# A change to a kernel

A Trainium2 kernel in raw Bass. Each change is traced through the code before it is run; then its result is given, and at the end why.

## The inputs

From the reference program:

~~~python
kernel_name = 'mk_recurrent_d2_jaxref_r8_782e93'
~~~

The reference program's inputs, by name, type and shape:

~~~text
L0_attn_x: float32 [8, 512, 128]
L0_attn_Wq: float32 [128, 128]
L0_attn_bq: float32 [128]
L0_attn_Wk: float32 [128, 128]
L0_attn_bk: float32 [128]
L0_attn_Wv: float32 [128, 128]
L0_attn_bv: float32 [128]
L0_attn_Wf: float32 [128, 128]
L0_attn_bf: float32 [128]
L0_ffn_centroids: float32 [64, 128]
L0_ffn_expert_biases: float32 [64]
L0_ffn_Ws_up: float32 [128, 64]
L0_ffn_Ws_down: float32 [64, 128]
L0_ffn_W_up: float32 [64, 128, 64]
L0_ffn_W_down: float32 [64, 64, 128]
L1_attn_W: float32 [512, 128]
L1_attn_b: float32 [512]
L1_attn_ln_w: float32 [128]
L1_attn_ln_b: float32 [128]
L1_ffn_router_w: float32 [8, 128]
L1_ffn_w1: float32 [8, 128, 512]
L1_ffn_w2: float32 [8, 512, 128]
~~~

## The kernel

This version passes the check below. Parts that the changes do not touch are left out, as marked.

~~~python
import numpy as np
import concourse.bass as bass
from concourse import mybir
from contextlib import ExitStack
ALU = mybir.AluOpType
ACT = mybir.ActivationFunctionType
AX = mybir.AxisListType
F32 = mybir.dt.float32
BF16 = mybir.dt.bfloat16
I32 = mybir.dt.int32
F16 = mybir.dt.float16
P = 128
D = 128
BATCH, SEQ = 8, 512
NTOK = BATCH * SEQ
TOK = 512
TILES = TOK // P
PASSES = BATCH // 2
# ... lines 19 to 22 left out
SCALE = 8.0
LN_EPS = 1e-5
E0, K0 = 64, 8
E1, K1 = 8, 2
CAPACITY = int(1.25 * NTOK * K1 / E1) + 1
UNITS = 32
CT = 11
CR = -(-CAPACITY // CT)
PLACES = CT * CR
REC = D + 2 * E1
NOWHERE = 1 << 20
WS = 64.0
QS = 16.0
# ... lines 36 to 52 left out
    def first(self):
        return isinstance(self.i, int) and self.i == 0 and self.p == 0
# ... lines 55 to 60 left out
def passes(eng, body):
    body(0)
    with eng.Fori(1, PASSES - 1) as i:
        body(i)
    body(PASSES - 1)
def apart(eng):
    eng.nop(nofuse=True)
UPC = (1, 4)
# ... lines 69 to 75 stand in the diff
LAG = 4
CHUNK = 8
JOBS = 2 * UNITS // CHUNK
YS = WS * WS
RAWS = 4
class Ahead:
    def __init__(self, nc, ctx):
        def sb(name, shape, dt=F32):
            return ctx.enter_context(nc.sbuf_tensor("p_" + name, shape, dt))
        def sem(name):
            return ctx.enter_context(nc.semaphore("p_" + name))
        self.gates = sb("gates", [P, SLOTS * GROUP, TOK])
# ... lines 88 to 91 left out
        self.sT = sb("sT", [P, TOK])
# ... lines 93 to 97 left out
        self.gate_in = [sem(f"gate_in{k}") for k in range(SLOTS)]
# ... lines 99 to 108 left out
def chunk(j):
    layer = int(j > JOBS)
    k = j - layer * (JOBS + 1)
    return layer, k % 2, slice(k // 2 * CHUNK, k // 2 * CHUNK + CHUNK), k % RAWS, (layer * JOBS + k) // RAWS + 1
def load_chunk(sp, io, pre, j):
    layer, side, units, k, _ = chunk(j)
    src = io[("up", "down")[side] + str(layer)]
    sp.dma_start(pre.raw[:, k], src[:, units, :]).then_inc(pre.raw_in[k], 16)
# ... lines 117 to 124 left out
def split_weights(dve, pre, j):
    def lift(j, side, layer, src, part):
        high, low = ((pre.wuh, pre.wul), (pre.wdh, pre.wdl))[side]
        dve.tensor_scalar(high[layer][part], src, WS, None, ALU.mult).then_inc(pre.wsplit, 1)
# ... lines 129 to 136 left out
    layer, side, units, k, order = chunk(j)
    dve.wait_ge(pre.raw_in[k], 16 * order)
    lift(j + layer, side, layer, pre.raw[:, k], (slice(None), units, slice(None)))
def attention_phase(nc, io, scratch, ident, consts_ready, pre):
    with ExitStack() as ctx:
        def sb(name, shape, dt=F32):
            return ctx.enter_context(nc.sbuf_tensor(name, shape, dt))
        def sem(name):
            return ctx.enter_context(nc.semaphore(name))
# ... lines 146 to 156 left out
        stats = sb("a_stats", [P, TILES, 6])
        meanvar = sb("a_meanvar", [P, TILES, 2])
        rstd = sb("a_rstd", [P, TILES, 1])
        vareps = sb("a_vareps", [P, TILES, 1])
        cvareps = sb("a_cvareps", [P, 1])
        neghalf = sb("a_neghalf", [P, TILES])
        xnT = sb("a_xnT", [P, TOK])
# ... lines 164 to 184 left out
        cmv = sb("a_cmv", [P, 2])
        crstd = sb("a_crstd", [P, 1])
        cn = sb("a_cn", [P, D])
        cT = sb("a_cT", [P, TOK])
        sT, s_out = pre.sT, pre.s_out
# ... lines 190 to 207 left out
        ln_eps, c_eps = sem("a_ln_eps"), sem("a_c_eps")
        ln_stats, ln_aggr, ln_rstd = sem("a_ln_stats"), sem("a_ln_aggr"), sem("a_ln_rstd")
        xn_ready = sem("a_xn_ready")
        misc_full, misc_free = sem("a_misc_full"), sem("a_misc_free")
        first_part, split, xsplit = sem("a_first_part"), sem("a_split"), sem("a_xsplit")
        x_out = sem("a_x_out")
# ... lines 214 to 229 left out
        c_stats, c_aggr, c_rstd, cn_done = (sem(f"a_c_{n}") for n in ("stats", "aggr", "rstd", "norm"))
# ... lines 231 to 253 left out
        def slot(s, tau, kt):
# ... lines 255 to 271 left out
        def period(f):
            def body(i):
                for p in range(2):
                    for tau in range(TILES):
                        f(Stage(i, p), tau)
# ... lines 277 to 299 left out
        def _(sp):
# ... lines 301 to 401 left out
            def step(s, tau):
                n, m = s.next(), s.after_next()
                more, further = not s.last(), not s.ending()
# ... lines 405 to 438 left out
        def _(pool):
# ... lines 440 to 517 left out
            def step(s, tau):
                n, m, more, further = s.next(), s.after_next(), not s.last(), not s.ending()
# ... lines 520 to 544 left out
        def _(act):
# ... lines 546 to 588 left out
            def step(s, tau):
                for kt in range(KT):
                    for g in range(NG):
# ... lines 592 to 594 left out
                        act.activation(probs[:, kt % 2, g, :], score[:, g % 2, :], ACT.Exp,
                                       scale=SCALE / (QS * QS)
# ... lines 597 to 719 left out
        def _(dve):
# ... lines 721 to 809 left out
            def bias_rows():
# ... lines 811 to 823 left out
                for a in range(3):
                    r = slice(32 * a, 32 * a + 1)
                    for side in range(2):
                        dve.tensor_scalar(brows[r, side], bpart[a][r, side].unsqueeze(1).broadcast_to([1, TILES, D]),
                                          1.0, None, ALU.mult).then_inc(b_parts, 1)
            def scaled_weights():
                dve.wait_ge(qk_w_in, 32)
                for side, w in enumerate((wq, wk)):
                    dve.tensor_scalar(wscaled[side][:], w[:], QS, None, ALU.mult).then_inc(w_scaled, 1)
# ... lines 833 to 853 left out
            def step(s, tau):
                n, m, more, further = s.next(), s.after_next(), not s.last(), not s.ending()
# ... lines 856 to 891 left out
                        split_weights(dve, pre, (tau - 2) * KT + kt)
            passes(dve, period(step))
            split_weights(dve, pre, JOBS)
            last = Stage(PASSES - 1, 1)
# ... lines 896 to 908 stand in the diff
DVE_USES = [u for u in USES[0] if u in DVE_USES]
ACT_USES = [u for u in USES[0] if u in ACT_USES]
POOL_AT = {"rstd": 8, "crstd": 25}
SENT_AT = (27, 29, 31)
SENT_LATER = (1, 3, 5, 7, 9)
SENDS = len(SENT_AT) + len(SENT_LATER)
PER = {"unit": NQ, "gate": (2 * 16 * GROUPS // SLOTS, 0), "once": (1, 0), "prep": (1, 0),
       "st_in": (32, 0), "ep_in": (32, 0), "m_full": (len(USES[0]), 0), "x_out": (16, 0),
       "act_rel": (len(ACT_USES), 0), "dve_rel": (len(DVE_USES), 0), "dma": (16, 0),
       "tiles": (TILES, 0), "logits": (1, 0), "sent": (16 * SENDS, 0)}
class Turn(Stage):
    def __init__(self, layer, i, p):
        Stage.__init__(self, i, p)
        self.layer = layer
    def n(self, counter, k):
        return self.layer * BATCH * PER[counter][0] + self.at(PER[counter][self.layer], k)
    def half(self, counter, k):
        return self.layer * PASSES * PER[counter][0] + self.own(PER[counter][self.layer], k)
    def first(self):
        return self.layer == 0 and Stage.first(self)
# ... lines 929 to 932 left out
            return Turn(0, self.i, 1)
        return None if self.ending() else Turn(0, self.i + 1, 0)
    def after_next(self):
        return None if self.ending() else Turn(0, self.i + 1, self.p)
# ... lines 937 to 950 stand in the diff
            for q in range(NQ[0]):
                if unit:
                    unit(s, q)
                if not s.first():
# ... lines 955 to 965 stand in the diff
        def sb(name, shape, dt=F32):
            return ctx.enter_context(nc.sbuf_tensor("m_" + name, shape, dt))
        def sem(name):
            return ctx.enter_context(nc.semaphore("m_" + name))
        wuh, wul, wdh, wdl = pre.wuh, pre.wul, pre.wdh, pre.wdl
        xh, xl = [pre.xh, sb("xh1", [P, TOK], F16)], [pre.xl, sb("xl1", [P, TOK], F16)]
        gates, gate_in = pre.gates, pre.gate_in
        sT = [sb(f"sT{p}", [P, TOK]) for p in range(2)]
# ... lines 974 to 980 stand in the diff
        neghalf = sb("neghalf", [P, TILES, 1])
        stats, mv = sb("stats", [P, TILES, 6]), sb("mv", [P, TILES, 2])
        cstats, cmv = sb("cstats", [P, TILES, 6]), sb("cmv", [P, TILES, 2])
        vareps, rstd, cvareps, crstd = (sb(n, [P, TILES, 1]) for n in ("vareps", "rstd", "cvareps", "crstd"))
        rec = [sb(f"rec{p}", [P, TILES, REC]) for p in range(2)]
# ... lines 986 to 1000 stand in the diff
        hps = ctx.enter_context(nc.psum_tensor("m_h", [P, max(HBANKS), 512], F32))
        yps = ctx.enter_context(nc.psum_tensor("m_y", [P, 512], F32))
        mps = ctx.enter_context(nc.psum_tensor("m_m", [P, NBANKS + 1, 512], F32))
        def cell_of(first, width):
            return mps[:, ROUTER, TILES * first:TILES * (first + width)].rearrange("p (t e) -> p t e", t=TILES)
        lg, both = cell_of(0, E1), cell_of(E1, E1)
        equal, rated = ([cell_of(E1 * (2 + 2 * k + j), E1) for j in range(K1)] for k in range(2))
        others = sb("others", grid)[:]
        picks = sb("picks", [P, K1, TILES, E1])
        chosen = [picks[:, k] for k in range(K1)]
        weighed = [cell_of(7 * E1, E1), sb("weighed1", grid)[:]]
        best = [sb("best0", [P, TILES, 1])[:], cell_of(8 * E1, 1)]
        share = [cell_of((8 + k) * E1 + 1, 1) for k in range(K1)]
# ... lines 1014 to 1026 stand in the diff
        lg_full = sem("lg_full")
        ln_stats, ln_aggr, ln_eps, ln_rstd = (sem("ln_" + n) for n in ("stats", "aggr", "eps", "rstd"))
        xn_ready, xn_out = sem("xn_ready"), sem("xn_out")
        placing, sent = sem("placing"), [sem(f"sent{p}") for p in range(2)]
        gate_lin, scan_done = sem("gate_lin"), sem("scan_done")
        z_done, h_done = sem("z_done"), sem("h_done")
        c_stats, c_aggr, c_eps, c_rstd = (sem("c_" + n) for n in ("stats", "aggr", "eps", "rstd"))
# ... lines 1034 to 1040 stand in the diff
        PER.update(top=(TOPS, 0), shares=(SHARES, 0), counting=(COUNTS, 0), placing=(PLACING, 0))
        def bank(b, name):
            return mps[:, USES[b.layer].index(name) % NBANKS, :]
        JOB_AT = {(0, 0, 0, 8): 0, (0, 0, 0, 16): 1, (0, 0, 0, 24): 2, (0, 0, 1, 12): 3, (0, 1, 0, 12): 4,
                  (0, 1, 1, 12): 5, (0, 2, 0, 12): 6, (0, 2, 1, 12): 7}
        def job_at(s, q):
            return JOB_AT.get((s.layer, s.i, s.p, q)) if isinstance(s.i, int) else None
        block = ctx.enter_context(nc.Block())
        @block.sync
        def _(sp):
# ... lines 1051 to 1053 left out
            def load_ep(s):
                sp.dma_start(sT[s.p][:], scratch["s0"][:, s.tokens()]).then_inc(ep_in[s.p], 16)
                x_t = io["x"].rearrange("(n p) d -> p n d", p=P)
                sp.dma_start(xres[s.p][:], x_t[:, s.tiles(), :]).then_inc(ep_in[s.p], 16)
# ... lines 1058 to 1064 left out
            def unit(s, q):
                if q < UNITS and q % GROUP == GROUP - 1:
                    g = q // GROUP + SLOTS
                    to = s if g < GROUPS else s.following()
                    if to:
                        sp.wait_ge(mul_done, s.n("unit", q + 1))
# ... lines 1071 to 1073 left out
                if k is not None and k + RAWS < JOBS:
                    sp.wait_ge(wsplit, 2 * (JOBS + 1 + k) + 4)
                    load_chunk(sp, io, pre, JOBS + 1 + k + RAWS)
            def follow(b, q):
                nxt = b.after_next()
                if q == 0 and nxt:
                    sp.wait_ge(up_done, b.n("unit", NQ[b.layer]))
# ... lines 1081 to 1088 stand in the diff
                        load_ep(nxt)
                if q == 12:
                    sp.wait_ge(xn_ready, b.n("tiles", TILES))
                    apart(sp)
                    out_t = scratch["xn1"].rearrange("(n p) d -> p n d", p=P)
                    sp.dma_start(out_t[:, b.tiles(), :], rec[b.p][:, :, 0:D]).then_inc(xn_out, 16)
                if q == 32:
                    sp.wait_ge(act_rel, b.n("act_rel", ACT_USES.index("sR") + 1))
# ... lines 1097 to 1103 stand in the diff
            sp.wait_ge(xn_out, 16 * BATCH)
            sp.wait_ge(s_out, 16 * BATCH)
            for p in range(2):
                sp.wait_ge(sent[p], 16 * SENDS * PASSES)
        @block.gpsimd
        def _(pool):
            pool.memset(ones[:], 1.0).then_inc(cst, 1)
            pool.memset(earlier[:], 1.0).then_inc(cst, 1)
            pool.iota(token[:], [[P, NTOK // P]], base=0, channel_multiplier=1,
                      allow_small_or_imprecise_dtypes=True).then_inc(cst, 1)
            pool.wait_ge(cst, 2)
            pool.affine_select(out=earlier[:], in_=earlier[:], compare_op=ALU.is_ge, fill=0.0, base=-1,
# ... lines 1116 to 1126 stand in the diff
                    apart(pool)
                t, k = j // K1, j % K1
                to = bass.IndirectOffsetOnAxis(slot[b.p][:, TILES * k + t:TILES * k + t + 1], 0)
                pool.indirect_dma_start(scratch["slots"], to, rec[b.p][:, t, :], None,
                                        bounds_check=E1 * PLACES - 1, oob_is_err=False).then_inc(sent[b.p], 16)
            def further(b, q):
                if q in SENT_LATER:
                    send(b, len(SENT_AT) + SENT_LATER.index(q))
            def follow(b, q):
                if q in SENT_AT:
# ... lines 1137 to 1145 stand in the diff
            run_stages(pool, unit, follow, further=further)
            for q in range(NQ[0]):
                follow(LAST, q)
                further(LAST.back(), q)
            for q in SENT_LATER:
                further(LAST, q)
        @block.scalar
        def _(act):
            def high_part(s, q):
                k, r, r0 = s.place(q), RING[s.layer], rows(q)
# ... lines 1156 to 1162 stand in the diff
                h = hps[0:rows(q), k % HBANKS[s.layer], :]
                act.activation(h, h, ACT.Silu, scale=1.0 / WS).then_inc(silu_done, 1)
                if q:
                    high_part(s, q - 1)
                elif not s.first():
                    b = s.back()
                    high_part(b, NQ[b.layer] - 1)
            def follow(b, q):
# ... lines 1171 to 1179 stand in the diff
                        if not b.first():
                            act.wait_ge(shared_out, b.n("shares", 0))
                        act.activation(tgap[:], gap[:], ACT.Tanh, scale=0.5).then_inc(tgap_done, 1)
                        continue
                    act.wait_ge(m_full, b.n("m_full", USES[0].index(name) + 1))
                    src = bank(b, name)
                    if name == "xnT":
# ... lines 1187 to 1199 stand in the diff
                                           ).then_inc(act_rel, 1)
                    elif name == "sR":
                        if not b.first():
                            act.wait_ge(s_out, b.n("dma", 0))
                        act.activation(srow[:].rearrange("p t d -> p (t d)"), src, ACT.Copy).then_inc(act_rel, 1)
                    elif name == "nT":
                        act.activation(src, src, ACT.Tanh, scale=lnw[:], bias=lnb[:]).then_inc(h_done, 1)
            act.wait_ge(w_in, 16 * W_LOADS)
            act.activation(bgh[:, 0:3], bg[:, 0:3], ACT.Copy, scale=0.5).then_inc(bias_done, 1)
            act.activation(bgh[:, 3:4], bg[:, 3:4], ACT.Copy).then_inc(bias_done, 1)
            act.wait_ge(bias_done, 2)
            run_stages(act, unit, follow)
            high_part(LAST, NQ[0] - 1)
            for q in range(NQ[0]):
                follow(LAST, q)
        @block.tensor
# ... lines 1216 to 1222 stand in the diff
                    pe.wait_ge(wsplit, 2 * JOBS + 4)
                if q == 0 and not s.first():
                    pe.wait_ge(g_done, s.n("once", 0))
                pe.matmul(yps[:], wdh[n][0:r0, q, :], hidh[0:r0, r, :], start=(q == 0), stop=False)
                pe.matmul(yps[:], wdl[n][0:r0, q, :], hidh[0:r0, r, :], start=False, stop=False)
                pe.matmul(yps[:], wdh[n][0:r0, q, :], hidl[0:r0, r, :], start=False, stop=(q == NQ[n] - 1)
                          ).then_inc(dn_done, 1)
            def unit(s, q):
                n, k = s.layer, s.place(q) % HBANKS[s.layer]
                if q == 0:
                    pe.wait_ge(st_in[s.p], s.half("st_in", 32))
                if s.first() and q < UNITS and q % CHUNK == 0:
# ... lines 1235 to 1243 stand in the diff
                pe.matmul(dst, low, xh[s.p][:], start=False, stop=True).then_inc(up_done, 1)
                if q >= LAG:
                    down(s, q - LAG)
                elif not s.first():
                    b = s.back()
                    down(b, NQ[b.layer] - LAG + q)
            def bank_free(b, name):
                order = USES[0]
                k = order.index(name)
                same = [j for j in range(len(order)) if j % NBANKS == k % NBANKS]
                prev = k < NBANKS
# ... lines 1255 to 1261 stand in the diff
            def follow(b, q):
                if q == PE_AT["logits"]:
                    pe.wait_ge(act_rel, b.n("act_rel", ACT_USES.index("xnT") + 1))
                    if not b.first():
                        pe.wait_ge(dve_rel, b.n("dve_rel", 0))
                    for t in range(TILES):
                        op = pe.matmul(lg[:, t, :], xnT[:, t * P:t * P + P], rw[:], start=True, stop=True)
                    op.then_inc(lg_full, 1)
                for name in [u for u in USES[b.layer] if PE_AT[u] == q]:
                    dst = bank(b, name)
                    bank_free(b, name)
                    if name == "prodT":
                        pe.wait_ge(prod_done, b.n("once", 1))
                        for t in range(TILES):
                            op = pe.transpose(dst[:, t * P:t * P + P], prod[:, t * P:t * P + P], ident[:])
                    elif name == "xnT":
                        pe.wait_ge(xn_ready, b.n("tiles", TILES))
# ... lines 1279 to 1282 left out
                    elif name == "rank":
                        pe.wait_ge(shared_out, b.n("shares", SHARES))
# ... lines 1285 to 1293 left out
                    elif name == "cT":
                        pe.wait_ge(scan_done, b.n("prep", 1))
                        for t in range(TILES):
                            op = pe.transpose(dst[:, t * P:t * P + P], cell[:, t * P:t * P + P], ident[:])
                    elif name == "sR":
                        pe.wait_ge(dve_rel, b.n("dve_rel", DVE_USES.index("nT") + 1))
                        for t in range(TILES):
                            op = pe.transpose(dst[:, t * P:t * P + P], s1[:, t * P:t * P + P], ident[:])
                    elif name == "nT":
                        pe.wait_ge(dve_rel, b.n("dve_rel", DVE_USES.index("cT") + 1))
# ... lines 1304 to 1309 left out
            for k in range(LAG):
                down(LAST, NQ[0] - LAG + k)
            for q in range(NQ[0]):
                follow(LAST, q)
        @block.vector
        def _(dve):
            def unit(s, q):
                k, r, r0 = s.place(q), RING[s.layer], rows(q)
                dve.wait_ge(silu_done, s.n("unit", q + 1))
# ... lines 1319 to 1335 stand in the diff
                for name in steps_at(DVE_AT, q):
                    if name == "prod":
                        dve.wait_ge(g_done, b.n("once", 1))
# ... lines 1339 to 1383 stand in the diff
                        if not b.first():
                            dve.wait_ge(m_full, b.n("m_full", 0))
# ... lines 1386 to 1395 stand in the diff
                        if not b.first():
                            dve.wait_ge(c_rstd, b.n("prep", 0))
                        apart(dve)
                        for t in range(TILES):
                            dve.bn_stats(cstats[:, t, :], bank(b, "cT")[:, t * P:t * P + P]).then_inc(c_stats, 1)
                    elif name == "caggr":
                        dve.wait_ge(c_stats, b.n("tiles", TILES))
# ... lines 1403 to 1410 stand in the diff
                            dve.wait_ge(m_full, b.n("m_full", 0))
                        for t in range(TILES):
                            op = dve.tensor_scalar(cn[:, t, :], bank(b, "cT")[:, t * P:t * P + P], cmv[:, t, 0:1],
                                                   crstd[:, t, :], ALU.subtract, ALU.mult)
                        op.then_inc(dve_rel, 1)
                    elif name in ("top0", "top1"):
                        k = int(name[-1])
                        n = 6 * k
                        src = others if k else lg
                        if k:
                            dve.wait_ge(top, b.n("top", 6))
                        else:
                            dve.wait_ge(lg_full, b.n("logits", 1))
                        dve.tensor_reduce(best[k], src, AX.X, ALU.max).then_inc(top, 1)
                        dve.wait_ge(top, b.n("top", n + 1))
                        dve.tensor_tensor(equal[k], src, wide(best[k]), ALU.is_equal).then_inc(top, 1)
                        dve.wait_ge(top, b.n("top", n + 2))
                        dve.tensor_tensor(rated[k], equal[k], priority[:].broadcast_to(grid), ALU.mult
                                          ).then_inc(top, 1)
                        dve.wait_ge(top, b.n("top", n + 3))
                        dve.tensor_reduce(prior[k], rated[k], AX.X, ALU.max).then_inc(top, 1)
                        dve.wait_ge(top, b.n("top", n + 4))
# ... lines 1433 to 1438 stand in the diff
                        else:
                            dve.wait_ge(top, b.n("top", 5))
                            dve.scalar_tensor_tensor(others, chosen[0], -3.0e38, lg, ALU.mult, ALU.add
                                                     ).then_inc(top, 1)
                    elif name == "share":
                        dve.wait_ge(tgap_done, b.n("prep", 1))
                        for k, sign in enumerate((0.5, -0.5)):
                            dve.tensor_scalar(share[k], tgap[:], sign / YS, 0.5 / YS, ALU.mult, ALU.add
                                              ).then_inc(shared_out, 1)
                        for k in range(K1):
                            dve.wait_ge(shared_out, b.n("shares", 1 + 2 * k))
                            dve.tensor_tensor(weighed[k], chosen[k], wide(share[k]), ALU.mult
                                              ).then_inc(shared_out, 1)
                        dve.wait_ge(shared_out, b.n("shares", 4))
# ... lines 1453 to 1468 stand in the diff
                        dve.wait_ge(dve_rel, b.n("dve_rel", DVE_USES.index("rank") + 1))
                        dve.tensor_tensor(placed, ranked.unsqueeze(1).broadcast_to([P, K1, TILES, E1]), picks[:], ALU.mult
                                          ).then_inc(counting, 1)
                        dve.wait_ge(counting, b.n("counting", 1))
                        dve.tensor_reduce(place[:], placed, AX.X, ALU.add).then_inc(placing, 1)
# ... lines 1474 to 1480 stand in the diff
                        dve.wait_ge(counting, b.n("counting", 2))
                        dve.tensor_tensor(taken[:], taken[:], both[:, 0:1, :], ALU.add).then_inc(counting, 1)
            dve.memset(neghalf[:], -0.5).then_inc(dcst, 1)
            dve.memset(taken[:], 0.0).then_inc(dcst, 1)
            for e in range(E1):
# ... lines 1486 to 1492 stand in the diff
NB = len(BLOCKS)
FC = UPC[1]
ALL = E1 * NB
XLAG = 3
XBANKS = 4
XRING = 5
XBUFS = 3
PIECES = NTOK // (TILES * P)
PBUFS = 4
def expert_phase(nc, io, scratch, ident, pre):
    with ExitStack() as ctx:
        def sb(name, shape, dt=F32):
            return ctx.enter_context(nc.sbuf_tensor("e_" + name, shape, dt))
        def sem(name):
            return ctx.enter_context(nc.semaphore("e_" + name))
        def ps(name, shape):
            return ctx.enter_context(nc.psum_tensor("e_" + name, shape, F32))
# ... lines 1510 to 1512 left out
        hidh, hidl = sb("hidh", [P, XRING, 512], F16), sb("hidl", [P, XRING, 512], F16)
        yT = [sb(f"yT{k}", [P, 512]) for k in range(2)]
        yrow = [sb(f"yrow{k}", [CR, n, D]) for k, (_, n) in enumerate(BLOCKS)]
        kept = {n: sb(n, [P, PIECES, TILES * D]) for n in ("x1", "s1", "xn1")}
# ... lines 1517 to 1519 left out
        hps, yps = ps("h", [P, XBANKS, 512]), ps("y", [P, 2, 512])
# ... lines 1521 to 1523 left out
        up_done, silu_done, hi_done, lo_done, dn_done = (sem(n + "_done") for n in ("up", "silu", "hi", "lo", "dn"))
# ... lines 1525 to 1528 left out
        base_done, sum_full, g_done, scaled_done, added = (sem(n) for n in ("base", "sum", "g", "scaled", "added"))
# ... lines 1530 to 1540 left out
        def _(sp):
# ... lines 1542 to 1555 left out
            for b in range(NB):
                sp.wait_ge(put[b], put_by(b, E1))
# ... lines 1558 to 1591 left out
        def _(act):
# ... lines 1593 to 1622 left out
            for n in range(PIECES):
                act.wait_ge(sum_full, n + 1)
                bank = hps[:, n % XBANKS, :]
                act.activation(bank, bank, ACT.Silu).then_inc(g_done, 1)
        @block.tensor
        def _(pe):
# ... lines 1629 to 1678 left out
            for n in range(PIECES):
# ... lines 1680 to 1683 left out
                bank = hps[:, n % XBANKS, :]
# ... lines 1685 to 1688 left out
        def _(dve):
# ... lines 1690 to 1695 left out
            def result_rows(B):
# ... lines 1697 to 1700 left out
                share = rows_in[e % XBUFS][:, t0:t0 + nt, D + e:D + e + 1]
# ... lines 1702 to 1717 left out
            for n in range(PIECES):
# ... lines 1719 to 1721 left out
                bank = hps[:, n % XBANKS, :]
                dve.tensor_tensor(scaled[n % 2], bank, kept["s1"][:, n, :], ALU.mult).then_inc(scaled_done, 1)
# ... lines 1724 to 1726 left out
                dve.scalar_tensor_tensor(done[n % PBUFS], scaled[n % 2], 0.5, kept["x1"][:, n, :], ALU.mult, ALU.add
                                         ).then_inc(added, 1)
def build_program(nc, io):
    def dram(name, shape, dt=F32):
        return nc.dram_tensor("t_" + name, shape, dt, kind="Internal").ap()
# ... lines 1732 to 1754 left out
def kernel(**inputs):
# ... lines 1756 to 1778 left out
    io = {k: nc.dram_tensor(k, v.shape, mybir.dt.from_np(v.dtype), kind="ExternalInput").ap()
          for k, v in arrays.items()}
    io["out"] = nc.dram_tensor("out", [NTOK, D], F32, kind="ExternalOutput").ap()
# ... lines 1782 to 1784 left out
~~~

## The check

Each version is built for the chip and then run in the instruction-level simulator with its race detector on. The run must end, and the outputs must be finite and agree with the reference within bounds. A version can fail by a data race, a semaphore race, a deadlock, NaN or inf, wrong values, a read of memory that it has not written, or a refusal by the build. The simulator fills memory that was never written with NaN and refuses most reads of bytes that still belong to an earlier tile. The race detector takes semaphore waits and drains, with what follows from them, as order. Queue order serves between TensorE's matmuls and transposes, except in the row-tile case below; on another engine it does not order a compute instruction's write after an earlier compute instruction's read, whatever the distance. It also counts as data races, when nothing orders them, two engines on one PSUM bank and 32-partition quadrant, reads included; two matmuls from different row tiles of one tiling mode into one bank and quadrant; and two Pool instructions in which different Q7 cores both read or both write the same 16 partitions, the cores being counted from each operand's start partition. A wait on an engine's compute instruction covers its earlier compute instructions. Most reads of SBUF or PSUM bytes last written under another tensor's name are refused, padding included.

## Change 1, to the kernel above

~~~diff
--- before.py
+++ after.py
@@ -69,7 +69,7 @@
 GROUP = 2
 GROUPS = UNITS // GROUP
 SLOTS = E1 // GROUP
-HBANKS = (3, 4)
+HBANKS = (4, 4)
 NQ = (UNITS + 1, UNITS)
 SHARED = D // 2
 RING = (6, 8)
@@ -896,13 +896,14 @@
             for work in (context, denominators, context_stats, context_meanvar, context_vareps):
                 work(last, TILES - 1)
 USES = (["prodT", "xnT", "f", "i", "z", "o", "rank", "cT", "nT", "sR"], [])
-DVE_USES = ["prodT", "z", "rank", "cT", "nT"]
-ACT_USES = [u for u in USES[0] if u not in DVE_USES]
+DVE_USES = ["rank", "cT", "nT"]
+HELD = ["prodT", "f", "z"]
+ACT_USES = [u for u in USES[0] if u not in DVE_USES + HELD]
 NBANKS = 2
 ROUTER = NBANKS
 PE_AT = {"prodT": 6, "xnT": 13, "logits": 14, "f": 15, "i": 16, "z": 17, "o": 18, "rank": 22, "cT": 23,
          "nT": 29, "sR": 32}
-ACT_AT = {"g": 3, "xnT": 13, "f": 15, "i": 16, "z": 17, "o": 18, "share": 19, "nT": 29, "sR": 32}
+ACT_AT = {"g": 3, "x1": 7, "xnT": 13, "f": 15, "i": 16, "z": 17, "o": 18, "share": 19, "nT": 29, "sR": 32}
 DVE_AT = {"prod": 4, "xadd": 6, "stats": 7, "norm": 10, "top0": 15, "lin_f": 16, "top1": 18,
           "iz": 19, "scan": 20, "share": 21, "slots": 24, "cstats": 24, "caggr": 25, "cnorm": 27, "s1": 30}
 USES = (sorted(USES[0], key=lambda u: (PE_AT[u], USES[0].index(u))), USES[1])
@@ -937,14 +938,19 @@
     def second(self):
         return Stage.first(Turn(0, self.i, 1 - self.p)) and self.p == 1
     def place(self, q):
-        return self.p * NQ[self.layer] + q
+        return (2 * self.i + self.p) * NQ[self.layer] + q
     def tiles(self):
         return bass.ds(self.i * (2 * TILES) + self.p * TILES, TILES)
 def rows(q):
     return P if q < UNITS else SHARED
 def steps_at(table, q):
     return [k for k, v in table.items() if v == q]
-def run_stages(eng, unit, follow, written_out=False, further=None):
+DVE_LOW = (4, 10, 16, 22, 28)
+def low_count(u):
+    stage, q = divmod(u, NQ[0])
+    on_dve = stage * len(DVE_LOW) + sum(k <= q for k in DVE_LOW)
+    return (u + 1 - on_dve, on_dve)
+def run_stages(eng, unit, follow, further=None):
     def body(i):
         for p in range(2):
             s = Turn(0, i, p)
@@ -955,11 +961,8 @@
                     follow(s.back(), q)
                     if further and not s.second():
                         further(s.back().back(), q)
-    if written_out:
-        for i in range(PASSES):
-            body(i)
-    else:
-        passes(eng, body)
+    for i in range(PASSES):
+        body(i)
 LAST = Turn(0, PASSES - 1, 1)
 def mixture_phase(nc, io, scratch, ident, pre):
     with ExitStack() as ctx:
@@ -974,7 +977,7 @@
         xres = [sb(f"xres{p}", [P, TILES, D]) for p in range(2)]
         hid = sb("hid", [P, RING[0], TOK])
         hidh, hidl = sb("hidh", [P, RING[0], TOK], F16), sb("hidl", [P, RING[0], TOK], F16)
-        gT, prod = sb("gT", [P, TOK]), sb("prod", [P, TOK])
+        prod = sb("prod", [P, TOK])
         xnew = sb("xnew", [P, TILES, D])
         wg, bg, bgh = pre.wg, pre.bg, sb("bgh", [P, 4])
         lnw, lnb, rw = pre.lnw, pre.lnb, pre.rw
@@ -986,15 +989,14 @@
         slot = [sb(f"slot{p}", [P, K1 * TILES], I32) for p in range(2)]
         token = sb("token", [P, NTOK // P, 1])
         xnT, srow = sb("xnT", [P, TOK]), sb("srow", [P, TILES, D])
-        tg = {g: sb("tanh_" + g, [P, TOK]) for g in "fio"}
+        tg = {g: sb("tanh_" + g, [P, TOK]) for g in "io"}
         gate_f = sb("gate_f", [P, TOK])
-        iz, cell, s1 = (sb(n, [P, TOK]) for n in ("iz", "cell", "s1"))
+        cell, s1 = (sb(n, [P, TOK]) for n in ("cell", "s1"))
         cn = sb("cn", [P, TILES, D])
         grid = [P, TILES, E1]
         priority = sb("priority", [P, 1, E1])
         gap, tgap = sb("gap", [P, TILES, 1]), sb("tgap", [P, TILES, 1])
         over, place = sb("over", grid), sb("place", [P, K1, TILES])
-        start_of = sb("start_of", [P, K1, TILES])
         selh = sb("selh", grid, BF16)
         taken = sb("taken", [P, 1, E1], BF16)
         ones, earlier = sb("ones", [P, P], BF16), sb("earlier", [P, P], BF16)
@@ -1014,13 +1016,17 @@
         priors = sb("priors", [P, K1, TILES, 1])
         prior = [priors[:, k] for k in range(K1)]
         ranked = cell_of(10 * E1, E1)
+        second = cell_of(6 * E1, E1)
+        start_of = mps[:, ROUTER, 14 * E1 * TILES:14 * E1 * TILES + K1 * TILES].rearrange("p (k t) -> p k t", k=K1)
         placed = mps[:, ROUTER, 12 * E1 * TILES:(12 + K1) * E1 * TILES].rearrange("p (k t e) -> p k t e", k=K1, t=TILES)
         w_in, wsplit = pre.w_in, pre.wsplit
         cst, dcst = sem("cst"), sem("dcst")
         st_in = [pre.st_in, sem("st_in")]
         ep_in = [sem(f"ep_in{p}") for p in range(2)]
         up_done, dn_done = sem("up_done"), sem("dn_done")
-        silu_done, mul_done, hi_done, lo_done = (sem(n + "_done") for n in ("silu", "mul", "hi", "lo"))
+        silu_done, mul_done, hi_done = (sem(n + "_done") for n in ("silu", "mul", "hi"))
+        lo_done = (sem("pool_lo_done"), sem("dve_lo_done"))
+        x_added, x_kept, f_done, iz_done = (sem(n) for n in ("x_added", "x_kept", "f_done", "iz_done"))
         g_done, prod_done, x_out = sem("g_done"), sem("prod_done"), sem("x_out")
         m_full = sem("m_full")
         act_rel, dve_rel = sem("act_rel"), sem("dve_rel")
@@ -1034,7 +1040,7 @@
         bias_done, s_out = sem("bias_done"), sem("s_out")
         top, tgap_done, shared_out, counting = (sem(n) for n in ("top", "tgap", "shares", "counting"))
         W_LOADS = 5
-        TOPS = 6 + 5 + 1
+        TOPS = 6 + 5 + 2
         PLACING = 5
         SHARES = 2 + 2 + 1 + 1
         COUNTS = 3
@@ -1081,8 +1087,7 @@
                     apart(sp)
                     load(nxt)
                 if q == 7:
-                    sp.wait_ge(dve_rel, b.n("dve_rel", 1))
-                    apart(sp)
+                    sp.wait_ge(x_kept, b.n("once", 1))
                     out_t = scratch["x1"].rearrange("(n p) d -> p n d", p=P)
                     sp.dma_start(out_t[:, b.tiles(), :], xnew[:]).then_inc(x_out, 16)
                     if nxt:
@@ -1097,7 +1102,7 @@
                     apart(sp)
                     out_t = scratch["s1"].rearrange("(n p) d -> p n d", p=P)
                     sp.dma_start(out_t[:, b.tiles(), :], srow[:]).then_inc(s_out, 16)
-            run_stages(sp, unit, follow, written_out=True)
+            run_stages(sp, unit, follow)
             for q in range(NQ[0]):
                 follow(LAST, q)
             sp.wait_ge(x_out, 16 * BATCH)
@@ -1116,11 +1121,13 @@
                                pattern=[[1, P]], channel_multiplier=-1).then_inc(cst, 1)
             def unit(s, q):
                 k, r, r0 = s.place(q), RING[s.layer], rows(q)
+                if q in DVE_LOW:
+                    return
                 pool.wait_ge(hi_done, s.n("unit", q + 1))
                 if not (s.first() and q < min(RING)):
                     pool.wait_ge(dn_done, s.n("unit", q - min(RING) + 1))
                 pool.tensor_tensor(hidl[0:r0, k % r, :], hid[0:r0, k % r, :], hidh[0:r0, k % r, :],
-                                   ALU.subtract).then_inc(lo_done, 1)
+                                   ALU.subtract).then_inc(lo_done[0], 1)
             def send(b, j):
                 if j == 0:
                     pool.wait_ge(placing, b.n("placing", PLACING))
@@ -1137,9 +1144,13 @@
                     send(b, SENT_AT.index(q))
                 for name in steps_at(POOL_AT, q):
                     if name == "rstd":
+                        pool.wait_ge(ln_aggr, b.n("tiles", TILES))
+                        pool.tensor_scalar(vareps[:], mv[:, :, 1:2], LN_EPS, None, ALU.add).then_inc(ln_eps, 1)
                         pool.wait_ge(ln_eps, b.n("prep", 1))
                         pool.tensor_tensor(rstd[:], vareps[:], neghalf[:], ALU.pow).then_inc(ln_rstd, 1)
                     elif name == "crstd":
+                        pool.wait_ge(c_aggr, b.n("tiles", TILES))
+                        pool.tensor_scalar(cvareps[:], cmv[:, :, 1:2], 4 * LN_EPS, None, ALU.add).then_inc(c_eps, 1)
                         pool.wait_ge(c_eps, b.n("prep", 1))
                         pool.tensor_tensor(crstd[:], cvareps[:], neghalf[:], ALU.pow).then_inc(c_rstd, 1)
             pool.wait_ge(dcst, 2 + E1)
@@ -1156,7 +1167,8 @@
                 act.wait_ge(mul_done, s.n("unit", q + 1))
                 if not (s.first() and q < min(RING)):
                     act.wait_ge(dn_done, s.n("unit", q - min(RING) + 1))
-                act.activation(hidh[0:r0, k % r, :], hid[0:r0, k % r, :], ACT.Copy).then_inc(hi_done, 1)
+                gated = hps[:, k % HBANKS[0], :] if q in DVE_LOW else hid[0:r0, k % r, :]
+                act.activation(hidh[0:r0, k % r, :], gated, ACT.Copy).then_inc(hi_done, 1)
             def unit(s, q):
                 k = s.place(q)
                 act.wait_ge(up_done, s.n("unit", q + 1))
@@ -1171,9 +1183,13 @@
                 for name in steps_at(ACT_AT, q):
                     if name == "g":
                         act.wait_ge(dn_done, b.n("unit", NQ[b.layer]))
+                        act.activation(bank(b, "xnT"), yps[:], ACT.Silu, scale=1.0 / YS).then_inc(g_done, 1)
+                        continue
+                    if name == "x1":
+                        act.wait_ge(x_added, b.n("once", 1))
                         if not b.first():
-                            act.wait_ge(prod_done, b.n("once", 0))
-                        act.activation(gT[:], yps[:], ACT.Silu, scale=1.0 / YS).then_inc(g_done, 1)
+                            act.wait_ge(x_out, b.n("x_out", 0))
+                        act.activation(xnew[:].rearrange("p t d -> p (t d)"), bank(b, "prodT"), ACT.Copy).then_inc(x_kept, 1)
                         continue
                     if name == "share":
                         act.wait_ge(top, b.n("top", TOPS))
@@ -1187,13 +1203,13 @@
                         act.activation(xnT[:], src, ACT.Copy).then_inc(act_rel, 1)
                     elif name in "fizo":
                         w = "fioz".index(name)
-                        if not b.first():
-                            if name == "f":
-                                act.wait_ge(gate_lin, b.n("prep", 0))
-                            elif name in "io":
-                                reader = DVE_USES.index("z" if name == "i" else "nT") + 1
-                                act.wait_ge(dve_rel, b.n("dve_rel", reader - len(DVE_USES)))
-                        if name == "z":
+                        if not b.first() and name == "i":
+                            act.wait_ge(iz_done, b.n("once", 0))
+                        if not b.first() and name == "o":
+                            act.wait_ge(dve_rel, b.n("dve_rel", 0))
+                        if name == "f":
+                            act.activation(src, src, ACT.Tanh, scale=0.5, bias=bgh[:, w:w + 1]).then_inc(f_done, 1)
+                        elif name == "z":
                             act.activation(src, src, ACT.Tanh, bias=bgh[:, w:w + 1]).then_inc(z_done, 1)
                         else:
                             act.activation(tg[name][:], src, ACT.Tanh, scale=0.5, bias=bgh[:, w:w + 1]
@@ -1216,7 +1232,8 @@
         def _(pe):
             def down(s, q):
                 n, r, r0 = s.layer, s.place(q) % RING[s.layer], rows(q)
-                pe.wait_ge(lo_done, s.n("unit", q + 1))
+                on_dve = q in DVE_LOW
+                pe.wait_ge(lo_done[on_dve], low_count(s.place(q))[on_dve])
                 if s.first() and q < UNITS and q % CHUNK == 0:
                     pe.wait_ge(wsplit, 4 * (q // CHUNK) + 4)
                 if s.first() and q == UNITS:
@@ -1235,9 +1252,12 @@
                     pe.wait_ge(wsplit, 4 * (q // CHUNK) + 2)
                 if s.first() and q == UNITS:
                     pe.wait_ge(wsplit, 2 * JOBS + 4)
-                ring = HBANKS[n]
-                if not (s.first() and q < ring):
-                    pe.wait_ge(mul_done, s.n("unit", q - ring + 1))
+                if not (s.first() and q < HBANKS[n]):
+                    old = s.place(q) - HBANKS[n]
+                    if old % NQ[0] in DVE_LOW:
+                        pe.wait_ge(lo_done[1], low_count(old)[1])
+                    else:
+                        pe.wait_ge(mul_done, old + 1)
                 dst, high, low = hps[0:rows(q), k, :], wuh[n][:, q, 0:rows(q)], wul[n][:, q, 0:rows(q)]
                 pe.matmul(dst, high, xh[s.p][:], start=True, stop=False)
                 pe.matmul(dst, high, xl[s.p][:], start=False, stop=False)
@@ -1255,7 +1275,10 @@
                 old = order[same[-1] if prev else k - NBANKS]
                 if prev and b.first():
                     return
-                if old in ACT_USES:
+                if old in HELD:
+                    reader = {"prodT": (xn_ready, "tiles", TILES), "f": (gate_lin, "prep", 1), "z": (scan_done, "prep", 1)}
+                    pe.wait_ge(reader[old][0], b.n(reader[old][1], reader[old][2]))
+                elif old in ACT_USES:
                     pe.wait_ge(act_rel, b.n("act_rel", ACT_USES.index(old) + 1 - prev * len(ACT_USES)))
                 else:
                     pe.wait_ge(dve_rel, b.n("dve_rel", DVE_USES.index(old) + 1 - prev * len(DVE_USES)))
@@ -1319,17 +1342,27 @@
                 if q < UNITS and q % (GROUP * UPC[s.layer]) == 0:
                     g = q // (GROUP * UPC[s.layer])
                     dve.wait_ge(gate_in[g % SLOTS], s.n("gate", 16 * 2 * (g // SLOTS + 1)))
-                if not (s.first() and q < min(RING)):
-                    dve.wait_ge(lo_done, s.n("unit", q - min(RING) + 1))
+                if k >= RING[0] and (k - RING[0]) % NQ[0] not in DVE_LOW:
+                    dve.wait_ge(lo_done[0], low_count(k - RING[0])[0])
                 if q < UNITS:
-                    dve.tensor_tensor(hid[:, k % r, :], hps[:, k % HBANKS[s.layer], :], gates[:, (q // UPC[s.layer]) % (SLOTS * GROUP), :],
-                                      ALU.mult).then_inc(mul_done, 1)
+                    h = hps[:, k % HBANKS[0], :]
+                    gated = h if q in DVE_LOW else hid[:, k % r, :]
+                    dve.tensor_tensor(gated, h, gates[:, q % (SLOTS * GROUP), :], ALU.mult).then_inc(mul_done, 1)
                 else:
                     dve.tensor_scalar(hid[0:r0, k % r, :], hps[0:r0, k % HBANKS[s.layer], :], WS, None, ALU.mult
                                       ).then_inc(mul_done, 1)
+                if q - 1 in DVE_LOW:
+                    low_part(s, q - 1)
                 k = job_at(s, q)
                 if k is not None:
                     split_weights(dve, pre, JOBS + 1 + k)
+            def low_part(s, q):
+                k = s.place(q)
+                dve.wait_ge(hi_done, s.n("unit", q + 1))
+                if k >= RING[0]:
+                    dve.wait_ge(dn_done, k - RING[0] + 1)
+                dve.tensor_tensor(hidl[:, k % RING[0], :], hps[:, k % HBANKS[0], :], hidh[:, k % RING[0], :],
+                                  ALU.subtract).then_inc(lo_done[1], 1)
             def wide(t):
                 return t.broadcast_to(grid)
             def follow(b, q):
@@ -1339,45 +1372,41 @@
                         dve.wait_ge(ep_in[b.p], b.half("ep_in", 32))
                         if not b.first():
                             dve.wait_ge(m_full, b.n("m_full", 1 - PER["m_full"][0]))
-                        dve.tensor_tensor(prod[:], gT[:], sT[b.p][:], ALU.mult).then_inc(prod_done, 1)
+                        dve.tensor_tensor(prod[:], bank(b, "xnT"), sT[b.p][:], ALU.mult).then_inc(prod_done, 1)
                     elif name == "xadd":
                         dve.wait_ge(m_full, b.n("m_full", 1))
-                        if not b.first():
-                            dve.wait_ge(x_out, b.n("x_out", 0))
-                        dve.tensor_tensor(xnew[:].rearrange("p t d -> p (t d)"),
-                                          xres[b.p][:].rearrange("p t d -> p (t d)"), bank(b, "prodT"), ALU.add
-                                          ).then_inc(dve_rel, 1)
+                        dve.tensor_tensor(bank(b, "prodT"), xres[b.p][:].rearrange("p t d -> p (t d)"), bank(b, "prodT"),
+                                          ALU.add).then_inc(x_added, 1)
                     elif name == "stats":
-                        dve.wait_ge(dve_rel, b.n("dve_rel", 1))
+                        dve.wait_ge(x_added, b.n("once", 1))
                         if not b.first():
                             dve.wait_ge(ln_rstd, b.n("prep", 0))
                         apart(dve)
                         for t in range(TILES):
-                            dve.bn_stats(stats[:, t, :], xnew[:, t, :]).then_inc(ln_stats, 1)
+                            dve.bn_stats(stats[:, t, :], bank(b, "prodT")[:, t * P:t * P + P]).then_inc(ln_stats, 1)
                         dve.wait_ge(ln_stats, b.n("tiles", TILES))
                         apart(dve)
                         for t in range(TILES):
                             dve.bn_aggr(mv[:, t, :], stats[:, t, :]).then_inc(ln_aggr, 1)
-                        dve.wait_ge(ln_aggr, b.n("tiles", TILES))
-                        dve.tensor_scalar(vareps[:], mv[:, :, 1:2], LN_EPS, None, ALU.add).then_inc(ln_eps, 1)
                     elif name == "norm":
                         dve.wait_ge(ln_rstd, b.n("prep", 1))
+                        dve.wait_ge(x_kept, b.n("once", 1))
                         if not b.first():
                             dve.wait_ge(m_full, b.n("m_full", 2 - len(USES[0])))
                             dve.wait_ge(xn_out, b.n("dma", 0))
                         if not (b.first() or b.second()):
                             dve.wait_ge(sent[b.p], b.half("sent", 0))
                         for t in range(TILES):
-                            dve.tensor_scalar(rec[b.p][:, t, 0:D], xnew[:, t, :], mv[:, t, 0:1], rstd[:, t, :],
+                            dve.tensor_scalar(rec[b.p][:, t, 0:D], bank(b, "prodT")[:, t * P:t * P + P], mv[:, t, 0:1], rstd[:, t, :],
                                               ALU.subtract, ALU.mult).then_inc(xn_ready, 1)
                     elif name == "lin_f":
-                        dve.wait_ge(act_rel, b.n("act_rel", ACT_USES.index("f") + 1))
-                        dve.tensor_scalar(gate_f[:], tg["f"][:], 0.5, 0.5, ALU.mult, ALU.add).then_inc(gate_lin, 1)
+                        dve.wait_ge(f_done, b.n("once", 1))
+                        dve.tensor_scalar(gate_f[:], bank(b, "f"), 0.5, 0.5, ALU.mult, ALU.add).then_inc(gate_lin, 1)
                     elif name == "iz":
                         dve.wait_ge(act_rel, b.n("act_rel", ACT_USES.index("i") + 1))
                         dve.wait_ge(z_done, b.n("prep", 1))
-                        dve.scalar_tensor_tensor(iz[:], tg["i"][:], 1.0, bank(b, "z"), ALU.add, ALU.mult
-                                                 ).then_inc(dve_rel, 1)
+                        dve.scalar_tensor_tensor(bank(b, "z"), tg["i"][:], 1.0, bank(b, "z"), ALU.add, ALU.mult
+                                                 ).then_inc(iz_done, 1)
                     elif name == "s1":
                         dve.wait_ge(act_rel, b.n("act_rel", ACT_USES.index("o") + 1))
                         dve.wait_ge(h_done, b.n("prep", 1))
@@ -1386,10 +1415,11 @@
                         dve.scalar_tensor_tensor(s1[:], tg["o"][:], 1.0, bank(b, "nT"), ALU.add, ALU.mult
                                                  ).then_inc(dve_rel, 1)
                     elif name == "scan":
-                        dve.wait_ge(dve_rel, b.n("dve_rel", DVE_USES.index("z") + 1))
+                        dve.wait_ge(iz_done, b.n("once", 1))
+                        dve.wait_ge(gate_lin, b.n("prep", 1))
                         if not b.first():
                             dve.wait_ge(m_full, b.n("m_full", USES[0].index("cT") + 1 - len(USES[0])))
-                        dve.tensor_tensor_scan(cell[:], gate_f[:], iz[:], 0.0, ALU.mult, ALU.add
+                        dve.tensor_tensor_scan(cell[:], gate_f[:], bank(b, "z"), 0.0, ALU.mult, ALU.add
                                                ).then_inc(scan_done, 1)
                     elif name == "cstats":
                         dve.wait_ge(m_full, b.n("m_full", USES[0].index("cT") + 1))
@@ -1403,8 +1433,6 @@
                         apart(dve)
                         for t in range(TILES):
                             dve.bn_aggr(cmv[:, t, :], cstats[:, t, :]).then_inc(c_aggr, 1)
-                        dve.wait_ge(c_aggr, b.n("tiles", TILES))
-                        dve.tensor_scalar(cvareps[:], cmv[:, :, 1:2], 4 * LN_EPS, None, ALU.add).then_inc(c_eps, 1)
                     elif name == "cnorm":
                         dve.wait_ge(c_rstd, b.n("prep", 1))
                         if not b.first():
@@ -1433,6 +1461,7 @@
                         dve.tensor_tensor(chosen[k], rated[k], wide(prior[k]), ALU.is_equal
                                           ).then_inc(top, 1)
                         if k:
+                            dve.tensor_tensor(second, rated[k], wide(prior[k]), ALU.is_equal).then_inc(top, 1)
                             if not b.first():
                                 dve.wait_ge(tgap_done, b.n("prep", 0))
                             dve.tensor_tensor(gap[:], best[0], best[1], ALU.subtract).then_inc(top, 1)
@@ -1453,16 +1482,16 @@
                         dve.tensor_tensor(rec[b.p][:, :, D:D + E1], weighed[0], weighed[1], ALU.add).then_inc(shared_out, 1)
                         if not b.first():
                             dve.wait_ge(m_full, b.n("m_full", USES[0].index("rank") + 1 - len(USES[0])))
-                        dve.tensor_tensor(selh[:], chosen[0], chosen[1], ALU.add).then_inc(shared_out, 1)
+                        dve.tensor_tensor(selh[:], chosen[0], second, ALU.add).then_inc(shared_out, 1)
                     elif name == "slots":
                         dve.wait_ge(m_full, b.n("m_full", USES[0].index("rank") + 1))
                         ranks = bank(b, "rank")[:, 0:TILES * E1].rearrange("p (t e) -> p t e", e=E1)
                         dve.tensor_scalar(over[:], ranks, float(CAPACITY), float(NOWHERE), ALU.is_ge, ALU.mult
                                           ).then_inc(placing, 1)
-                        dve.scalar_tensor_tensor(rec[b.p][:, :, D + E1:].bitcast(I32), chosen[1], float(NTOK),
+                        dve.scalar_tensor_tensor(rec[b.p][:, :, D + E1:].bitcast(I32), second, float(NTOK),
                                                  token[:, TILES * (2 * b.i + b.p):TILES * (2 * b.i + b.p + 1), :]
                                                  .broadcast_to(grid), ALU.mult, ALU.add).then_inc(placing, 1)
-                        dve.tensor_scalar(start_of[:], priors[:].rearrange("p k t o -> p k (t o)"), -float(PLACES),
+                        dve.tensor_scalar(start_of, priors[:].rearrange("p k t o -> p k (t o)"), -float(PLACES),
                                           float(E1 * PLACES), ALU.mult, ALU.add).then_inc(placing, 1)
                         dve.wait_ge(placing, b.n("placing", 1))
                         dve.tensor_tensor(ranked, ranks, over[:], ALU.add).then_inc(dve_rel, 1)
@@ -1474,7 +1503,7 @@
                         dve.wait_ge(placing, b.n("placing", 4))
                         if not (b.first() or b.second()):
                             dve.wait_ge(sent[b.p], b.half("sent", 0))
-                        dve.tensor_tensor(slot[b.p][:].rearrange("p (k t) -> p k t", k=K1), place[:], start_of[:], ALU.add
+                        dve.tensor_tensor(slot[b.p][:].rearrange("p (k t) -> p k t", k=K1), place[:], start_of, ALU.add
                                           ).then_inc(placing, 1)
                         dve.tensor_reduce(both[:, 0:1, :].rearrange("p o e -> p e o"), selh[:].rearrange("p t e -> p e t"),
                                           AX.X, ALU.add).then_inc(counting, 1)
@@ -1486,7 +1515,7 @@
                 dve.memset(priority[:, :, e:e + 1], float(E1 - e)).then_inc(dcst, 1)
             dve.wait_ge(dcst, 2 + E1)
             dve.wait_ge(cst, 4)
-            run_stages(dve, unit, follow, written_out=True)
+            run_stages(dve, unit, follow)
             for q in range(NQ[0]):
                 follow(LAST, q)
 BLOCKS = ((0, 4), (4, 4), (8, 3))
~~~

### Trace

1. The diff, in order.
 - HBANKS becomes (4, 4).
 - DVE_USES shrinks to rank, cT, nT. HELD = prodT, f, z is new. ACT_AT gains "x1" at 7.
 - `place` counts over all stages. DVE_LOW and `low_count` are new. `run_stages` is always unrolled.
 - The SBUF tiles gT, tanh_f, iz and start_of go. PSUM cells `second` and `start_of` come.
 - lo_done splits in two. x_added, x_kept, f_done and iz_done are new. TOPS = 13.
 - SP's x1 store waits on x_kept.
 - Pool skips the DVE_LOW units and takes over vareps and cvareps.
 - ACT's "g" writes bank(xnT), "x1" copies bank(prodT) to xnew, and f's tanh runs in place.
 - PE changes its down, up and `bank_free` waits.
 - DVE multiplies in place in `hps` for low units, gains `low_part`, and does xadd, stats, norm, iz and scan on PSUM. `second` and `start_of` are in the router bank.

2. PSUM space. `hps` takes max(4, 4) = 4 banks, `yps` 1 and `mps` NBANKS + 1 = 3, so 8 of 8. It fits.

3. Router cells, as fp32 columns (TILES = 4, E1 = 8).
 - lg is at 0, both at 32, equal at 64 and 96, rated at 128 and 160, and `second` at 192 to 223.
 - weighed[0] is at 224, best/share around 256 to 319, ranked at 320, placed at 384 to 447, and start_of at 448 to 455.
 - Nothing printed overlaps.
 - Each instruction that reads `second` or `start_of` pairs it with an SBUF tensor, so no instruction has two PSUM tensor inputs.
 - Rewriting `second` in the next stage follows `lg_full`. PE posts that after waiting `dve_rel` for the whole previous stage, whose last increment (s1) comes after the reads. Closed.

4. TOPS. top0 makes 6 increments. top1 makes max, equal, rated, prior, chosen, second and gap, 7. The total of 13 matches.

5. Low units, for q = 4 in stage 0 (k = 4, bank 0).
 - DVE multiplies in place. ACT `high_part` waits mul_done 5. DVE `low_part` runs inside unit 5 and waits hi_done 5, then increments lo_done[1] to 1.
 - PE's unit 8 reuses bank 0. old = 4 is in DVE_LOW, and `low_count(4)` = (4, 1), so it waits lo_done[1] ≥ 1.
 - For unit 9, old = 5 and it waits mul_done 6.
 - In stage 1, q = 0 gives k = 33 and old = 29, an ordinary unit, so it waits mul_done 30. All are consistent.
 - Does `low_part` deadlock? It needs `high_part(s, 4)`, which ACT issues after silu 5; DVE has already waited for that silu. No cycle.

6. The hid ring. For k = 10, k - 6 = 4 is a low unit and hid slot 4 was not written by it, so the wait is skipped. There is no earlier reader at k - 12. At k = 16, k - 6 = 10 is low too, and slot 4 holds no live hid read. At k = 12 the wait is lo_done[0] ≥ low_count(6)[0] = 6, which covers unit 6. Sound.

7. "g" into bank 1 (xnT's bank). Is ACT's earlier read of sR from bank 1 ordered before this write, since ACT queue order does not serve? "g" waits dn_done for all 33 units of b. That down needs lo_done of unit 32, which needs hi_done of unit 32, and ACT issues that one after `follow(b-1, 32)`. The chain covers the sR read. DVE's prod waits g_done, and PE's xnT transpose waits xn_ready, later than prod. Closed.

8. Bank 0 in order: prodT, f, z, rank, nT. PE's prodT waits dve_rel of the previous s1. DVE xadd waits m_full 1, then rewrites bank 0 in place and posts x_added. Two readers follow.
 - ACT at q = 7: `act.wait_ge(x_added, b.n("once", 1))`, and x_out when not first, then `act.activation(xnew..., bank(b, "prodT"), ACT.Copy).then_inc(x_kept, 1)`.
 - DVE at q = 7: `dve.wait_ge(x_added, b.n("once", 1))`, and ln_rstd of the previous stage when not first, then four `dve.bn_stats(stats[:, t, :], bank(b, "prodT")[...])`.

9. Is any order drawn between these two reads?
 - x_kept is waited on by SP and by "norm" at q = 10, not by "stats".
 - ACT's x1 waits on no ln_stats or ln_aggr.
 - Before "stats", DVE's unit 7 waits silu_done of unit 7, which ACT issues ahead of x1 in `unit(s, 7)`; it says nothing of x1. `low_part` runs only when q - 1 is in DVE_LOW, and 6 is not.
 - ACT's `high_part(s, 6)` just before x1 waits mul_done of unit 6, earlier than stats.
 - The dn_done and gate_in waits concern PE and loads.
 So the first such pair, for b = stage 0, is unordered.

10. The pair occupies all 128 partitions of one 2 KiB bank. The Trainium skill's PSUM page states that ScalarE read with VectorE read on one bank and quadrant raises PSUM_COLLISION, and the check counts reads too. Formerly stats read xnew in SBUF, so the exposure is new. In time the two also lie close: after silu 7, ACT does high 6 and then x1, while DVE does mul 7 and then bn_stats.

11. The rest of bank 0. Norm waits x_kept. PE's f waits xn_ready TILES, so it follows norm and x1. Tanh f is in place, then f_done, then lin_f; z waits gate_lin. iz waits z_done, scan waits iz_done and gate_lin, and rank waits scan_done. All ordered.

12. Pool's vareps waits ln_aggr, and the next stage's stats wait ln_rstd, so Pool's use of mv and vareps is safe. The cvareps path has the matching c_aggr wait and `c_rstd` wait before cstats.

13. Weighing: the new PSUM and semaphore chains close except one. ACT's x1 copy and DVE's bn_stats share bank 0 with only x_added before both, in every stage. The first stage that reaches q = 7 of its follow work should be reported as a PSUM bank conflict, before any output is compared. No earlier deadlock or build refusal was found.

Verdict before the run: it fails with a data race (chance of passing: 5 in 100).

### Result

The version failed with a data race.

~~~text
PsumBankConflict: PSUM bank conflict (core 0): DVE READ(m_m) and the earlier Activation READ(m_m) both use PSUM bank 5, partitions 0-31, and nothing orders them: the earlier instruction is Activation instruction #687 and engine DVE is only synchronized with Activation instructions through #685.
Prior Instruction I-8571 : ACT Activation wait:S[m_x_added]>=1 out=[dt.float32@m_xnew_set:[[512, 128], [1, 512]]] in=[dt.float32@m_m_set:[[1536, 128], [1, 512]], 0, 1, 0] func=ActivationFunctionType.Copy  update:S[m_x_kept]++1
Current Instruction I-12612 : DVE BNStats out=[dt.float32@m_stats_set:[[24, 128], [1, 6]]] in=[dt.float32@m_m_set:[[1536, 128], [1, 128]]]  update:S[m_ln_stats]++1
~~~

## Trying a fix

Steps 8 to 10 found this fault. Activation instruction #687 is the x1 copy, DVE's BNStats is the first stats read, and PSUM bank 5 is bank 0 of `mps`. A repair can put "stats" behind x_kept; that wait also covers the work behind x_added.

~~~diff
--- before.py
+++ after.py
@@ -1379,5 +1379,5 @@
                                           ALU.add).then_inc(x_added, 1)
                     elif name == "stats":
-                        dve.wait_ge(x_added, b.n("once", 1))
+                        dve.wait_ge(x_kept, b.n("once", 1))
                         if not b.first():
                             dve.wait_ge(ln_rstd, b.n("prep", 0))
~~~

All four BNStats reads now follow the copy out of the same bank, and x_kept follows x_added, so xadd stays ordered before them. The copy needs earlier units and the previous stage's x_out, whose store waits only on its own x_kept, so no cycle appears. The wait count is unchanged. What remains is a hidden fault in later stages or in left-out lines; the other chains on banks 0 and 1 appear closed. Chance of passing: 86 in 100.

The patched version passed the check.

The run confirms that "stats" behind `x_kept` removes the conflict and that no later fault shows in the simulator; the patched version was not run on a chip. It cures the fault. It gives up starting the statistics before the copy, so they now also wait for the previous stage's `x_out`. The forecast's store that "waits only on its own x_kept" is too narrow: SP first passes `sp.wait_ge(up_done, ...)` at q = 0 and, in `unit`, the `mul_done` waits up to q = 7. For the previous stage's store these wait on earlier work than this copy, so they close no cycle.

## Why change 1 failed

The rule that decides is in the check and on the Trainium skill's PSUM page: reads of one bank and quadrant by two engines conflict, so a shared wait on the producer is not enough. The passing kernel read SBUF `xnew` in "stats", so after the transposes only DVE's "xadd" read `prodT` in that bank.

On a chip (not run) an overlap would be harmful: the skill page measures ScalarE-read with VectorE-read raising PSUM_COLLISION and mostly returning wrong data.

The trace in hindsight. Step 9 decided it: `x_kept` is not waited on by "stats", and ACT's copy waits on no `ln_stats`. The recounted numbers hold: TOPS 13, `low_count(4)` = (4, 1), `low_count(6)[0]` = 6, old = 29 at k = 33, and `start_of` at columns 448 to 455. The pass of the patched version raises no simulator objection to the chains closed in steps 5 to 7, 11 and 12.

To carry over. When a change moves an intermediate from SBUF into PSUM and gives it a second reader on another engine, check that waits order the two engines' accesses against each other, directly or through a chain, since a shared wait on the producer leaves ScalarE and VectorE reads of one bank and quadrant free to collide, even at different columns.
